# A change to a kernel

A Trainium2 kernel in Tile. Each change is traced through the code before it is run; then its result is given, and at the end why.

## The reference

~~~python
import numpy as np
import jax
import jax.numpy as jnp
def _softmax(x, axis=-1):
    return jax.nn.softmax(x, axis=axis)
def _gelu(x):
    return jax.nn.gelu(x, approximate=True)
def _silu(x):
    return jax.nn.silu(x)
def _sigmoid(x):
    return jax.nn.sigmoid(x)
def _layernorm(x, axis=-1, eps=1e-05):
    m = jnp.mean(x, axis=axis, keepdims=True)
    v = jnp.var(x, axis=axis, keepdims=True)
    return (x - m) / jnp.sqrt(v + eps)
def _scatter_add(tgt, idx, src, axis=0):
    return tgt.at[idx].add(src)
def _segment_sum(src, seg, n):
    return jax.ops.segment_sum(src, seg, n)
kernel_name = 'mk_cond_resid_d2_seqx_r2_4a87ed'
def setup_inputs(seed: int=0):
    np.random.seed(seed)
    _w = jnp.asarray
    def _rec_inputs():
        import jax
        import jax.numpy as jnp
        _rk = jax.random.key(seed)
        x = -0.000125 + 0.9999 * jax.random.normal(jax.random.fold_in(_rk, 1), (4, 1024, 512), jnp.float32)
        _lenS = 1024 - jax.random.randint(jax.random.fold_in(_rk, 7), (4,), 0, max(1, 1024 // 4) + 1, jnp.int32)
        _lenS2 = 1024 - jax.random.randint(jax.random.fold_in(_rk, 8), (4,), 0, max(1, 1024 // 4) + 1, jnp.int32)
        cond_1024 = 0.00513981 + 1.0024 * jax.random.normal(jax.random.fold_in(_rk, 11), (4, 512), jnp.float32)
        return (x, cond_1024)
    x, cond_1024 = _rec_inputs()
    def _L0_cond_setup():
        import jax, jax.numpy as jnp
        import numpy as np
        IN_FEATURES = 512
        OUT_FEATURES = 512
        BATCH = 32
        SEQ = 512
        EPS = 1e-08
        key = jax.random.key(seed)
        k1, k2, k3 = jax.random.split(key, 3)
        Efou = jax.random.normal(k1, (BATCH, SEQ, IN_FEATURES), dtype=jnp.float32)
        y = jax.random.normal(k2, (BATCH, IN_FEATURES), dtype=jnp.float32)
        weight = jax.random.normal(k3, (IN_FEATURES, OUT_FEATURES), dtype=jnp.float32)
        return {'Efou': Efou, 'y': y, 'weight': weight}
    _L0_cond_all = _L0_cond_setup()
    _L0_cond_in = {k: v for k, v in _L0_cond_all.items() if k in ('weight',)}
    del _L0_cond_all
    def _L1_cond_setup():
        import jax, jax.numpy as jnp
        import numpy as np
        D, HS, HE, E, K = (512, 1024, 512, 8, 2)
        B, T = (4, 512)
        N_SHARED = 1
        key = jax.random.key(seed)
        ks = jax.random.split(key, 9)
        g = lambda k, shape, s: jax.random.normal(k, shape, jnp.float32) * s
        return {'x': g(ks[0], (B, T, D), 1.0), 't_emb': g(ks[1], (B, D), 1.0), 'router_W': g(ks[2], (2 * D, E), 0.01), 'router_bias': jnp.zeros((E,), jnp.float32), 'w1': g(ks[3], (D, HS), 0.02), 'w3': g(ks[4], (D, HS), 0.02), 'w2': g(ks[5], (HS, D), 0.02), 'W1e': g(ks[6], (E, D, HE), 0.02), 'W2e': g(ks[7], (E, HE, D), 0.02)}
    _L1_cond_all = _L1_cond_setup()
    _L1_cond_in = {k: v for k, v in _L1_cond_all.items() if k in ('router_W', 'router_bias', 'w1', 'w3', 'w2', 'W1e', 'W2e')}
    del _L1_cond_all
    return {'x': x, 'cond_1024': cond_1024, 'L0_cond_weight': _L0_cond_in['weight'], 'L1_cond_router_W': _L1_cond_in['router_W'], 'L1_cond_router_bias': _L1_cond_in['router_bias'], 'L1_cond_w1': _L1_cond_in['w1'], 'L1_cond_w3': _L1_cond_in['w3'], 'L1_cond_w2': _L1_cond_in['w2'], 'L1_cond_W1e': _L1_cond_in['W1e'], 'L1_cond_W2e': _L1_cond_in['W2e']}
def reference(x, cond_1024, L0_cond_weight, L1_cond_router_W, L1_cond_router_bias, L1_cond_w1, L1_cond_w3, L1_cond_w2, L1_cond_W1e, L1_cond_W2e):
    import jax
    import jax.numpy as jnp
    def _L0_cond_ref(Efou, y, weight):
        import jax, jax.numpy as jnp
        import numpy as np
        IN_FEATURES = 512
        OUT_FEATURES = 512
        BATCH = 32
        SEQ = 512
        EPS = 1e-08
        scale = 1.0 / np.sqrt(np.float32(weight.shape[0]))
        ys = y * scale
        d = jax.lax.rsqrt(jnp.einsum('bi,io->bo', ys * ys, weight * weight) + EPS)
        out = jnp.einsum('bsi,io->bso', Efou * ys[:, None, :], weight) * d[:, None, :]
        return out
    def _L1_cond_ref(x, t_emb, router_W, router_bias, w1, w3, w2, W1e, W2e):
        import jax, jax.numpy as jnp
        import numpy as np
        D, HS, HE, E, K = (512, 1024, 512, 8, 2)
        B, T = (4, 512)
        N_SHARED = 1
        Bb, Tt, C = x.shape
        xf = x.reshape(-1, C)
        tf = jnp.broadcast_to(t_emb[:, None, :], (Bb, Tt, C)).reshape(-1, C)
        N = xf.shape[0]
        shared = jax.nn.silu(xf @ w1) * (xf @ w3) @ w2
        s = jax.nn.sigmoid((jnp.concatenate([xf, tf], axis=-1) @ router_W).astype(jnp.float32))
        sel_scores = s + router_bias
        _, topk_idx = jax.lax.top_k(sel_scores, K)
        s_sel = jnp.take_along_axis(s, topk_idx, axis=1)
        denom = s_sel.sum(axis=1, keepdims=True)
        gates = jnp.where(denom > 1e-09, s_sel / (denom + 1e-09), 1.0 / K).astype(x.dtype)
        combine = jnp.zeros((N, E), x.dtype).at[jnp.arange(N)[:, None], topk_idx].add(gates)
        h = jax.nn.gelu(jnp.einsum('nc,ech->enh', xf, W1e), approximate=False)
        y = jnp.einsum('enh,ehc->enc', h, W2e)
        routed = jnp.einsum('ne,enc->nc', combine, y)
        return ((shared + routed) / (N_SHARED + K)).reshape(Bb, Tt, C)
    x = x + _L0_cond_ref(x, cond_1024, L0_cond_weight)
    x = x + _L1_cond_ref(x, cond_1024, L1_cond_router_W, L1_cond_router_bias, L1_cond_w1, L1_cond_w3, L1_cond_w2, L1_cond_W1e, L1_cond_W2e)
    return x
_drawn_inputs = setup_inputs
def setup_inputs(seed=0):
    import zlib
    import numpy as np
    out = dict(_drawn_inputs(seed))
    spreads = {'L1_cond_router_bias': (0.0, 0.769)}
    factors = {'L1_cond_router_W': 19.985}
    for name, (base, spread) in spreads.items():
        noise = np.random.default_rng([zlib.crc32(name.encode()), seed]).standard_normal(out[name].shape)
        drawn = base * np.exp(spread * noise) if base else spread * noise
        out[name] = jnp.asarray(drawn.astype(out[name].dtype))
    for name, factor in factors.items():
        out[name] = (out[name] * factor).astype(out[name].dtype)
    return out
~~~

## The kernel

This version passes the check below. Parts that the changes do not touch are left out, as marked.

~~~python
import math
from contextlib import ExitStack
import concourse.bass as bass
import concourse.tile as tile
from concourse import mybir
from concourse._compat import with_exitstack
from concourse.bass import ds, ts
FP = mybir.dt.float32
I32 = mybir.dt.int32
U32 = mybir.dt.uint32
AF = mybir.ActivationFunctionType
ALU = mybir.AluOpType
AX = mybir.AxisListType
P = 128
Q = 32
TB = 512
GS = 256
# ... lines 18 to 20 left out
TAIL = 2
# ... lines 22 to 37 left out
):
    nc = tc.nc
    B, S, D = x.shape
    HS = w1.shape[1]
    E, _, HE = w1e.shape
    N = B * S
    KC = D // P
    NB = N // TB
    NS = TB // P
    NT = N // P
    BPB = S // TB
    HSC = HS // P
    HC = HE // P
    SUB = GS // P
    SEGS = GS // Q
    SURE = 2 * N // GS
    NSLOT = SURE + E - 1
    ROWS = NSLOT * GS
    LINES = ROWS // Q
    scale = 1.0 / math.sqrt(D)
    third = 1.0 / 3.0
    early = NB - TAIL
    x_f = x.rearrange("b s d -> (b s) d")
    out_f = out.rearrange("b s d -> (b s) d")
    ctx.enter_context(tc.manual_schedule())
    const = ctx.enter_context(tc.tile_pool(name="const", bufs=1))
    big_pool = ctx.enter_context(tc.tile_pool(name="big", bufs=1))
    keep = ctx.enter_context(tc.tile_pool(name="keep", bufs=1))
    shw = ctx.enter_context(tc.tile_pool(name="shw", bufs=1))
    dram = ctx.enter_context(tc.tile_pool(name="dram", bufs=1, space=bass.MemoryType.DRAM))
# ... lines 68 to 71 left out
    def bank_b(name):
        return ps_b.tile([P, TB], FP, tag="b", name=name)
    x1_d = dram.tile([N, D], FP, name="x1_d")
    ys_d = dram.tile([ROWS, D], FP, name="ys_d")
    base_d = dram.tile([early * TB, D], FP, name="base_d")
# ... lines 77 to 90 left out
    big = [big_pool.tile([P, KC, TB], FP, name=f"big{i}") for i in range(early)]
    PAIRS = early // 2
    idx = [const.tile([P, NT], I32, name=f"idx{i}") for i in range(2)]
    gate = [const.tile([P, NT], FP, name=f"gate{i}") for i in range(2)]
# ... lines 95 to 100 left out
    score = const.tile([P, NT, E], FP, name="score")
# ... lines 102 to 104 left out
    w2_sb = shw.tile([P, HSC, D], FP, name="w2_sb")
    SEG = TB // Q * P
    seg3 = shw.tile([P, 3 * SEG], FP, name="seg3")
    w0t = shw.tile([P, KC * D], FP, name="w0t")
    x1T6 = keep.tile([P, KC, TB], FP, name="x1T6")
    zeros = w0t[:, 3 * KC // 2 * TB // 2 :]
    lin_ctx = ctx.enter_context(ExitStack())
    lin0 = lin_ctx.enter_context(tc.tile_pool(name="lin0", bufs=1))
    late2 = lin_ctx.enter_context(tc.tile_pool(name="late2", bufs=2))
    lin = lin_ctx.enter_context(tc.tile_pool(name="lin", bufs=2))
    cond_sb = late2.tile([B, D], FP, tag="partial", name="cond_sb")
# ... lines 116 to 128 left out
    segs, xTs, x1T = {}, {}, {}
    HALF = TB // 2
    HU, KH, TH = HSC // 2, KC // 2, TB // 2
    def new_seg(blk):
        segs[blk] = seg3[:, ts((blk + 1) % 3, SEG)].rearrange("p (q c) -> p q c", c=P)
    def load_segments_part(eng, blk, lo, n, g):
        v = x_f[ds(blk * TB + lo, n)].rearrange("(q i) (g c) -> g i q c", i=Q, c=P)
        eng.dma_start(out=segs[blk][ts(g, Q), ds(lo // Q, n // Q)], in_=v[g])
    def load_x(eng, blk):
        new_seg(blk)
        for g in range(KC):
            load_segments_part(eng, blk, 0, TB, g)
    def load_w0(eng, g, lo, hi):
        v = w0.rearrange("(g k j) o -> g j k o", g=KC, k=KC)
        eng.dma_start(out=w0_sb[ts(g, Q), lo:hi, :], in_=v[g][:, lo:hi, :])
# ... lines 144 to 153 left out
    pz = bank_b("pz")
    for _ in range(WARM // 2):
# ... lines 156 to 158 left out
    nc.gpsimd.affine_select(
        out=ident4, in_=ident4, compare_op=ALU.not_equal, fill=1.0, base=0, pattern=[[-1, B]], channel_multiplier=1
# ... lines 161 to 164 left out
    for k in range(KC):
        nc.gpsimd.affine_select(
            out=fold[ts(k, Q)],
            in_=fold[ts(k, Q)],
            compare_op=ALU.not_equal,
            fill=1.0,
            base=0,
# ... lines 172 to 174 left out
    rows_to_features(nc.gpsimd, rw_sb, router_w[ds(D, D)])
    nc.gpsimd.memset(rw_pad, 0.0)
    rows_to_features(nc.gpsimd, rw_pad[:, :, :E], router_w[:D])
# ... lines 178 to 181 left out
    pc = bank_b("pc")
    for k in range(KC):
        nc.tensor.transpose(pc[:, ds(k * B, B)], cond_p[:, k], ident4)
    for _ in range(WARM - WARM // 2):
        nc.tensor.matmul(pz, lhsT=idle[:, :P], rhs=idle, start=True, stop=True)
    nc.vector.tensor_copy(condT, pc[:, : KC * B].rearrange("p (k b) -> p k b", b=B))
    nc.vector.tensor_scalar(ysT, condT, scale, None, ALU.mult)
    nc.vector.memset(ys2, 0.0)
    nc.vector.tensor_tensor(ys2[:, :, :B], ysT, ysT, ALU.mult)
    before = const.tile([P, P], FP, name="before")
    nc.gpsimd.memset(before, 0.0)
    nc.gpsimd.affine_select(
        out=before, in_=before, compare_op=ALU.is_ge, fill=1.0, base=0, pattern=[[-1, P]], channel_multiplier=1
    )
    falling = const.tile([P, NT, E], FP, name="falling")
    for e in range(E):
        nc.gpsimd.memset(falling[:, :, e : e + 1], float(E - e))
    steps = const.tile([P, NSLOT], FP, name="steps")
    nc.gpsimd.iota(steps, pattern=[[1, NSLOT]], base=0, channel_multiplier=0, allow_small_or_imprecise_dtypes=True)
    token = const.tile([P, NT], I32, name="token")
    nc.gpsimd.iota(token, pattern=[[P, NT]], base=0, channel_multiplier=1)
    part = const.tile([P, 1], FP, name="part")
    for g in range(KC):
        nc.gpsimd.memset(part[ts(g, Q)], float(g))
# ... lines 206 to 211 left out
    def modulate(wm, b, k):
        nc.vector.tensor_scalar(
# ... lines 214 to 217 left out
            ALU.mult,
        )
    def new_xT(blk):
        xTs[blk] = lin.tile([P, KC, TB], FP, tag="xT", name=f"xT{blk}")
    def turn_x(blk, k, lo=0, n=TB):
        nc.vector.transpose(xTs[blk][:, k, ds(lo, n)], segs[blk][:, ds(lo // Q, n // Q), ts(k, Q)])
    wms = {0: new_wm(0)}
    new_xT(0)
    for k in range(KC):
# ... lines 227 to 231 left out
        if k > 0:
            for g in range(KC):
# ... lines 234 to 236 left out
                else:
                    if g == 0:
                        new_seg(1)
                    load_segments_part(nc.scalar, 1, 0, TB, g)
    for k in range(KC):
        turn_x(0, k, HALF, HALF)
    for k in range(KC):
        nc.vector.tensor_tensor(
# ... lines 245 to 247 left out
            ALU.mult,
        )
    norm_part = late2.tile([P, TB], FP, tag="partial", name="norm_part")
    def norm_by_chunk():
        pn = bank_b("pn")
        for k in range(KC):
            nc.tensor.matmul(
                pn[ts(k, Q)],
# ... lines 256 to 262 left out
    def norm():
        pd = bank_b("pd")
        for oc in range(KC):
            nc.tensor.matmul(
                pd[:, ds(oc * B, B)], lhsT=norm_part[:, ts(oc, P)], rhs=fold[:, :B], start=True, stop=True
            )
        pt = bank_b("pt")
# ... lines 270 to 277 left out
        nc.vector.tensor_scalar(var, pd[:, : KC * B], EPS, None, ALU.add)
# ... lines 279 to 281 left out
        nc.vector.tensor_tensor(newt, dmod, dmod, ALU.mult)
        nc.vector.tensor_tensor(newt, newt, var, ALU.mult)
        nc.vector.tensor_scalar(newt, newt, -0.5, 1.5, ALU.mult, ALU.add)
        nc.vector.tensor_tensor(dmod, dmod, newt, ALU.mult)
        nc.vector.tensor_copy(t_logit, pt[:, : B * E].rearrange("p (b e) -> p b e", e=E))
    def residual(blk, oc, pa):
        b = blk // BPB
        nc.vector.scalar_tensor_tensor(
            x1T[blk][:, oc, :], pa, dmod[:, ds(oc * B + b, 1)], xTs[blk][:, oc, :], ALU.mult, ALU.add
        )
    def turn_back(blk, ks):
        if blk not in backs:
            backs[blk] = late2.tile([P, TB // Q, P], FP, tag="back", name=f"back{blk}")
        for k in ks:
            nc.vector.transpose(backs[blk][:, :, ts(k, Q)], x1T[blk][:, k, :])
        if ks[-1] == KC - 1:
            store_segments(nc.sync, x1_d[ts(blk, TB)], backs[blk])
    partial = {}
    def logits_by_chunk(blk):
        pq = bank_b(f"pq{blk}")
        for k in range(KC):
            nc.tensor.matmul(
                pq[ts(k, Q)],
# ... lines 305 to 310 left out
        partial[blk] = late2.tile([P, TB], FP, tag="partial", name=f"partial{blk}")
        nc.scalar.activation(partial[blk], pq, AF.Copy)
    prs = {}
    def fold_logits(blk, s):
        if s == 0:
            prs[blk] = bank_b(f"pr{blk}")
        nc.tensor.matmul(prs[blk][:, ds(s * E, E)], lhsT=partial[blk][:, ts(s, P)], rhs=fold, start=True, stop=True)
        if s == NS - 1:
            b = blk // BPB
            nc.vector.tensor_tensor(
                score[:, ts(blk, NS), :],
                prs[blk][:, : NS * E].rearrange("p (s e) -> p s e", e=E),
                t_logit[:, b : b + 1, :].to_broadcast([P, NS, E]),
                ALU.add,
            )
    LO, HI = slice(0, TH), slice(TH, TB)
    t_of = {}
    t_tiles = [w0t[:, : 3 * KH * TH]]
    def token_sums(blk):
# ... lines 330 to 332 left out
        t1, t2, t4 = (v[:, n] for n in range(3))
        sub = lambda o, i0, i1: nc.vector.tensor_tensor(o, i0, i1, ALU.subtract)
        sub(t1, b[:, k1, HI], b[:, k1, LO])
        sub(t2, b[:, k2, HI], t1)
        sub(b[:, k1, HI], b[:, k2, HI], b[:, k1, HI])
        sub(t4, b[:, k2, LO], t2)
        t_of[blk] = (t1, t2, b[:, k1, HI], t4)
    def s_views(i, u):
        n = KH * P
        return [seg3[:, ds(((u * 2 + i) * 3 + m) * n, n)].rearrange("p (k c) -> p k c", k=KH) for m in range(3)]
    def weight_sums(u, matrices=(0, 1)):
        for i in matrices:
            s1, s2, s4 = s_views(i, u)
            a11, a12, a21, a22 = (
                w13[i][:, k, ts(2 * u + m, P)] for m in range(2) for k in (slice(0, KH), slice(KH, KC))
            )
            nc.vector.tensor_tensor(s1, a21, a22, ALU.add)
            nc.vector.tensor_tensor(s2, s1, a11, ALU.subtract)
            nc.vector.tensor_tensor(a21, a11, a21, ALU.subtract)
            nc.vector.tensor_tensor(s4, a12, s2, ALU.subtract)
    backs = {}
    for blk in range(NB):
        b = blk // BPB
        if blk < early:
            x1T[blk] = big[blk]
        elif blk == early:
            x1T[blk] = x1T6
        else:
            x1T[blk] = lin0.tile([P, KC, TB], FP, tag="w0sq", name=f"x1T{blk}")
        pas = [bank_a(f"pl{blk}_{oc}") for oc in range(KC)]
        if 2 < blk + 2 < NB:
            load_x(nc.sync, blk + 2)
        def product(oc, k, lo=0, n=TB):
            nc.tensor.matmul(
                pas[oc][:, ds(lo, n)],
                lhsT=wms[b][:, k, oc, :],
                rhs=xTs[blk][:, k, ds(lo, n)],
# ... lines 370 to 385 left out
        elif blk + 1 < NB:
# ... lines 387 to 406 left out
                turn_back(blk, [oc])
        if blk == 1:
            rows_to_features(nc.sync, w13[0], w1)
        if blk == 2:
            rows_to_features(nc.sync, w13[1], w3)
        if blk == 4:
            nc.sync.dma_start(out=w2_sb, in_=w2.rearrange("(k p) d -> p k d", p=P))
        if blk == early - 1:
            weight_sums(0)
        if blk == early:
            token_sums(0)
    def wide(v):
# ... lines 419 to 429 stand in the diff
        later["h"] = [work.tile([P, 2 * TB], FP, name=f"h{i}") for i in range(2)]
        rt = rt_ctx.enter_context(tc.tile_pool(name="rt", bufs=1))
        for name in ("sel", "hit", "one", "two"):
            later[name] = rt.tile([P, NT, E], FP, name=name)
        for name in ("picked", "run"):
            later[name] = rt.tile([P, E, NT], FP, name=name)
        for name in ("top", "den", "live", "half"):
            later[name] = rt.tile([P, NT], FP, name=name)
        for name in ("cnt", "shift", "ns", "upto"):
            later[name] = rt.tile([P, E], FP, name=name)
        later["last"] = rt.tile([P, E + 1], FP, name="last")
        later["full"] = rt.tile([P, E, N // GS], FP, name="full")
        later["edge"] = rt.tile([P, N // GS], FP, name="edge")
        later["own"] = rt.tile([P, NSLOT, E], FP, name="own")
        later["ownf"] = rt.tile([P, NSLOT], FP, name="ownf")
        later["high"] = [rt.tile([P, NT], I32, name=f"high{i}") for i in range(2)]
        later["low"] = [rt.tile([P, NT], I32, name=f"low{i}") for i in range(2)]
# ... lines 447 to 450 left out
    def pick(onehot):
# ... lines 452 to 454 left out
        nc.vector.tensor_tensor(hit, hit, falling, ALU.mult)
        nc.vector.tensor_reduce(top, hit, AX.X, ALU.max)
        nc.vector.tensor_tensor(onehot, falling, wide(top), ALU.is_equal)
    def pick_first():
        nc.vector.tensor_tensor(later["sel"], score, bias_sb.unsqueeze(1).to_broadcast([P, NT, E]), ALU.add)
        pick(later["one"])
    def pick_second():
        one, two, sel = later["one"], later["two"], later["sel"]
        nc.vector.scalar_tensor_tensor(sel, one, LOWEST, sel, ALU.mult, ALU.add)
        pick(two)
    def count():
        one, two, picked, run, last, cnt = (later[n] for n in ("one", "two", "picked", "run", "last", "cnt"))
        nc.vector.tensor_tensor(picked.rearrange("p e t -> p t e"), one, two, ALU.add)
        nc.vector.tensor_tensor_scan(
            run.rearrange("p e t -> p (e t)"), ones, picked.rearrange("p e t -> p (e t)"), 0.0, ALU.mult, ALU.add
        )
        nc.vector.memset(last[:, 0:1], 0.0)
        nc.vector.tensor_copy(last[:, 1:].unsqueeze(2), run[:, :, NT - 1 : NT])
        nc.vector.tensor_tensor(cnt, last[:, 1:], last[:, :E], ALU.subtract)
    def across():
# ... lines 475 to 477 left out
        nc.tensor.matmul(pp[:, ds(E, E)], lhsT=ones[:, :P], rhs=later["cnt"], start=True, stop=True)
    def slots_of_experts():
        pp, cnt, shift, last, edge, full, ns, upto, own, ownf = (
            later[n] for n in ("pp", "cnt", "shift", "last", "edge", "full", "ns", "upto", "own", "ownf")
        )
        nc.vector.tensor_tensor(shift, pp[:, :E], last[:, :E], ALU.subtract)
        nc.vector.tensor_copy(cnt, pp[:, ds(E, E)])
        nc.vector.tensor_scalar(edge, steps[:, : N // GS], float(GS), None, ALU.mult)
        nc.vector.tensor_tensor(
            full,
            cnt.unsqueeze(2).to_broadcast([P, E, N // GS]),
            edge.unsqueeze(1).to_broadcast([P, E, N // GS]),
            ALU.is_gt,
        )
        nc.vector.tensor_reduce(ns, full, AX.X, ALU.add)
        nc.vector.tensor_tensor_scan(upto, ones[:, :E], ns, 0.0, ALU.mult, ALU.add)
# ... lines 494 to 499 left out
        nc.vector.tensor_reduce(ownf, own, AX.X, ALU.add)
        nc.vector.tensor_scalar(owner, ownf[0:1, :], float(E - 1), None, ALU.min)
        nc.vector.tensor_scalar(spare, upto[0:1, E - 1 : E], float(SURE), None, ALU.subtract)
    def positions():
# ... lines 504 to 506 left out
        nc.vector.tensor_tensor(upto, upto, ns, ALU.subtract)
        nc.vector.scalar_tensor_tensor(shift, upto, float(GS), shift, ALU.mult, ALU.add)
        nc.vector.tensor_tensor(run, run, picked, ALU.subtract)
        nc.vector.tensor_tensor(run, run, shift.unsqueeze(2).to_broadcast([P, E, NT]), ALU.add)
        for onehot, i in ((later["one"], 0), (later["two"], 1)):
            nc.vector.tensor_tensor(hit, onehot, run.rearrange("p e t -> p t e"), ALU.mult)
            nc.vector.tensor_reduce(top, hit, AX.X, ALU.add)
# ... lines 514 to 518 left out
    def gates():
        hit, den, live, top, half = (later[n] for n in ("hit", "den", "live", "top", "half"))
        for onehot, g in ((later["one"], gate[0]), (later["two"], gate[1])):
            nc.vector.tensor_tensor(hit, onehot, score, ALU.mult)
            nc.vector.tensor_reduce(g, hit, AX.X, ALU.add)
        nc.vector.tensor_tensor(den, gate[0], gate[1], ALU.add)
        nc.vector.tensor_scalar(live, den, DENOM_MIN, None, ALU.is_gt)
        nc.vector.tensor_scalar(den, den, DENOM_MIN, None, ALU.add)
        nc.vector.reciprocal(top, den)
        nc.vector.tensor_tensor(top, top, live, ALU.mult)
        nc.vector.tensor_scalar(half, live, -0.5, 0.5, ALU.mult, ALU.add)
        for g in gate:
            nc.vector.tensor_tensor(g, g, top, ALU.mult)
            nc.vector.tensor_tensor(g, g, half, ALU.add)
            nc.vector.tensor_scalar(g, g, third, None, ALU.mult)
# ... lines 534 to 536 left out
    def scatter(first, n):
        part_ = slice(first, first + n)
        for i in range(2):
            nc.vector.scalar_tensor_tensor(
# ... lines 541 to 544 left out
                ALU.mult,
                ALU.add,
            )
        for t in range(first, first + n):
            for i in range(2):
# ... lines 550 to 554 left out
                    bounds_check=ROWS - 1,
                )
                for other in scatters:
                    tc.declare_no_dep(ins.ins, other.ins, reason="positions are distinct")
                scatters.append(ins)
    def read_tokens():
        raw = later["toks_raw"]
        v = tok_d.rearrange("(i l) o -> i (l o)", i=Q)
        for g in range(KC):
            nc.sync.dma_start(out=raw[ts(g, Q)], in_=v)
    def segment_index(lo, hi):
        nc.vector.tensor_scalar(toks[:, lo:hi], later["toks_raw"][:, lo:hi], float(KC), part, ALU.mult, ALU.add)
    pumps, passed = {}, []
# ... lines 568 to 580 stand in the diff
            self.blk, self.u = blk, u
            self.seven = False
        def product(self, out, i, n, start):
            blk, u = self.blk, self.u
            b = x1T[blk]
            k1, k2 = slice(0, KH), slice(KH, KC)
            c1, c2 = ts(2 * u, P), ts(2 * u + 1, P)
            w = w13[i]
            if n == 1:
                lhs, rhs = w[:, k1, c1], b[:, k1, LO]
            elif n == 2:
                lhs, rhs = w[:, k2, c1], b[:, k2, LO]
            else:
                t1, t2, t3, t4 = t_of[blk]
                s1, s2, s4 = s_views(i, u)
                lhs, rhs = {
                    3: (s4, b[:, k2, HI]),
                    4: (w[:, k2, c2], t4),
                    5: (s1, t1),
                    6: (s2, t2),
                    7: (w[:, k1, c2], t3),
                }[n]
            for k in range(KH):
                nc.tensor.matmul(
# ... lines 605 to 609 left out
                    skip_group_check=not start,
                )
        def begin(self):
            blk, u = self.blk, self.u
            self.chain = [bank_a(f"ch{i}_{blk}_{u}") for i in range(2)]
            self.other = [bank_a(f"ot{i}_{blk}_{u}") for i in range(2)]
            for i in range(2):
                self.product(self.chain[i][:, LO], i, 1, True)
            for i in range(2):
                self.product(self.other[i][:, LO], i, 2, True)
        def sevens(self):
            for i in range(2):
                self.product(self.other[i][:, HI], i, 7, True)
            self.seven = True
        def evict(self, m, cols):
            for c, p in zip(self.c, self.chain):
                nc.scalar.activation(c[:, m, cols], p[:, LO], AF.Copy)
        def add(self, half, m, cols):
            for c, p in zip(self.c, self.other):
                nc.vector.tensor_tensor(c[:, m, cols], p[:, half], c[:, m, cols], ALU.add)
# ... lines 630 to 635 stand in the diff
                if not self.seven:
                    self.product(self.other[i][:, HI], i, 7, True)
# ... lines 638 to 670 stand in the diff
                self.py[blk] = [bank_b(f"ps{blk}_{s}") for s in range(NS)]
            for s in range(NS):
                nc.tensor.matmul(
                    self.py[blk][s],
                    lhsT=self.h[:, m, ts(s, P)],
                    rhs=w2_sb[:, hc, :],
# ... lines 677 to 696 stand in the diff
        va = w1e.rearrange("e (g k j) h -> e g j k h", g=KC, k=KC, j=Q)
        for g in range(KC):
            nc.sync.dma_start(out=weights[j][0][ts(g, Q)], in_=va[ds(ev, 1), g][0])
    def fetch_second(j):
        ev = expert(j)
        nc.sync.dma_start(out=weights[j][1], in_=w2e.rearrange("e (k p) d -> e p k d", p=P)[ds(ev, 1)][0])
    def fetch_weights(j):
        fetch_first(j)
        fetch_second(j)
    def gather_early(j, lo, n):
        segment_index(j * SEGS + lo, j * SEGS + lo + n)
        gather_rows(j, lo, n)
    def gather_rows(j, lo=0, n=SEGS):
# ... lines 710 to 720 left out
    def turn_rows(j):
        xg[j] = later["xg"][j % 2]
        for k in range(KC):
            nc.vector.transpose(xg[j][:, k, :], rows[j][:, :, ts(k, Q)])
    class Slot:
# ... lines 726 to 730 left out
        def stage1(self, c):
            j = self.j
            per = TB // GS
            i = c % per
            if i == 0:
                self.ph = ps_a.tile([P, per, GS], FP, tag="a", name=f"ph{j}_{c}")
            for k in range(KC):
                nc.tensor.matmul(
                    self.ph[:, i],
                    lhsT=weights[j][0][:, k, ts(c, P)],
                    rhs=xg[j][:, k, :],
                    start=(k == 0),
                    stop=(k == KC - 1),
                )
# ... lines 745 to 751 stand in the diff
                turn_rows(self.j + 1)
            if self.j + 3 < self.end:
                gather_rows(self.j + 3)
            self.blocks()
            self.row_sum()
            parts[1]()
            self.stage1(2)
            parts[2]()
            self.weight_sums()
            self.stage1(3)
            parts[3]()
            if self.j + 3 < self.end:
                fetch_first(self.j + 3)
            task(2 * self.at)
            task(2 * self.at + 1)
        def blocks(self):
            k1, k2 = slice(0, HC // 2), slice(HC // 2, HC)
            t1, t2 = slice(0, P), slice(P, GS)
            h, w = self.h, weights[self.j][1]
            self.a11, self.a12, self.a21, self.a22 = h[:, k1, t1], h[:, k2, t1], h[:, k1, t2], h[:, k2, t2]
            self.b11, self.b12, self.b21, self.b22 = w[:, k1, LO], w[:, k1, HI], w[:, k2, LO], w[:, k2, HI]
            g = later["g"].rearrange("p (n k t) -> p n k t", k=HC // 2, t=P)
            self.s1, self.s2, self.s4, self.s3 = (g[:, n] for n in range(4))
            v = t_tiles[0].rearrange("p (n k t) -> p n k t", n=3, k=HC // 2)
            self.t1, self.t2, self.t4 = (v[:, n] for n in range(3))
        def row_sum(self):
            nc.vector.tensor_tensor(self.s3, self.a11, self.a21, ALU.subtract)
        def weight_sums(self):
            nc.vector.tensor_tensor(self.t1, self.b12, self.b11, ALU.subtract)
            nc.vector.tensor_tensor(self.t2, self.b22, self.t1, ALU.subtract)
            nc.vector.tensor_tensor(self.b12, self.b22, self.b12, ALU.subtract)
        def other_sums(self):
            nc.vector.tensor_tensor(self.t4, self.b21, self.t2, ALU.subtract)
            nc.vector.tensor_tensor(self.s1, self.a21, self.a22, ALU.add)
            nc.vector.tensor_tensor(self.s2, self.s1, self.a11, ALU.subtract)
            nc.vector.tensor_tensor(self.s4, self.a12, self.s2, ALU.subtract)
        def product(self, out, a, b, start):
            for k in range(HC // 2):
                nc.tensor.matmul(
                    out,
                    lhsT=a[:, k, :],
                    rhs=b[:, k, :],
                    start=start and k == 0,
                    stop=k == HC // 2 - 1,
                    skip_group_check=not start,
                )
        def evict(self, r, cols):
            nc.scalar.activation(self.r[r][:, cols], self.chain[:, LO], AF.Copy)
# ... lines 800 to 809 stand in the diff
            self.evict(0, LO)
            self.product(self.other[:, LO], self.a12, self.b21, True)
            self.product(self.other[:, HI], self.s3, self.b12, True)
            self.add(0, LO, LO)
        def part1(self):
            self.product(self.chain[:, LO], self.s2, self.t2, False)
            self.evict(1, LO)
        def part2(self):
            self.product(self.chain[:, LO], self.s1, self.t1, False)
            self.evict(1, HI)
            self.add(1, HI, HI)
        def part3(self):
            j = self.j
            self.product(self.chain[:, LO], self.s4, self.b22, False)
# ... lines 824 to 838 stand in the diff
            at = later["addr"][i][:, t : t + 1]
            nc.vector.tensor_copy(at, idx[i][:, t : t + 1])
            nc.gpsimd.indirect_dma_start(
                out=picks[t][i],
                out_offset=None,
                in_=ys_d,
                in_offset=bass.IndirectOffsetOnAxis(ap=at.bitcast(U32), axis=0),
                bounds_check=ROWS - 1,
# ... lines 847 to 855 stand in the diff
        xg0 = slot.tile([P, KC, GS], FP, name="xg0")
        xg1 = t_tiles[1][:, : KC * GS].rearrange("p (k t) -> p k t", k=KC)
        later["xg"] = [xg0, xg1]
        later["segs"] = slot.tile([P, 3 * SEGS, P], FP, name="xsegs")
        later["xseg"] = [later["segs"][:, ts(i, SEGS), :] for i in range(3)]
# ... lines 861 to 870 stand in the diff
    units += [Shared(blk, u) for blk in range(early, NB) for u in range(HU)]
    for i, unit in enumerate(units):
        unit.at = i
    tasks = {i: [] for i in range(2 * len(units))}
    def run_tasks(i):
        for task in tasks[i]:
            task()
    def clear_rows(i):
        nc.scalar.dma_start(out=ys_d[ds(SURE * GS + i * P, P)], in_=zeros)
    for u, work in (
        (6 * HU + 2, [lambda: nc.vector.memset(zeros, 0.0)]),
        (2, [sigmoid, pick_first]),
        (3, [pick_second, count]),
# ... lines 884 to 897 stand in the diff
        tasks[u] += work
    for u in range(1, HU):
        for i in range(2):
            tasks[2 * u - 2 + i].append(lambda u=u, i=i: weight_sums(u, (i,)))
    for i in range((NSLOT - SURE) * SUB):
        tasks[6 * HU + 4 + i].append(lambda i=i: clear_rows(i))
    for i in range(6):
        tasks[6 * HU + 4 + 2 * i].append(lambda i=i: gather_early(i // 2, i % 2 * SEGS // 2, SEGS // 2))
    for i in range(NT // 2):
# ... lines 907 to 919 stand in the diff
    logits_by_chunk(NB - 1)
    units[0].sevens()
    for s in range(NS):
        fold_logits(NB - 1, s)
    open_pools()
    prev = None
    for u, unit in enumerate(units):
        if u == late:
            for n in tc.Switch(later["spare"], E):
                prev.end = SURE + n
                last = prev
                for j in range(SURE, SURE + n):
                    slot = Slot(j)
                    slot.at, slot.end = prev.at + 1 + j - SURE, SURE + n
# ... lines 934 to 952 stand in the diff
    "L0_cond_weight",
    "L1_cond_router_W",
    "L1_cond_router_bias",
    "L1_cond_w1",
    "L1_cond_w3",
    "L1_cond_w2",
    "L1_cond_W1e",
    "L1_cond_W2e",
]
_OUTS = [((4, 1024, 512), "float32")]
def kernel(**inputs):
    import numpy as _np
# ... lines 965 to 970 left out
    for name in _INS:
        a = _np.ascontiguousarray(inputs[name])
        arrays[f"in_{name}_dram"] = a
        args.append(nc.dram_tensor(f"in_{name}_dram", a.shape, _mybir.dt.from_np(a.dtype), kind="ExternalInput").ap())
    for i, (shape, dtype) in enumerate(_OUTS):
        dt = _mybir.dt.from_np(_np.dtype(dtype))
        args.append(nc.dram_tensor(f"out_{i}_dram", shape, dt, kind="ExternalOutput").ap())
# ... lines 978 to 982 left out
~~~

## The check

Each version is built for the chip and then run in the instruction-level simulator with its race detector on. The run must end, and the outputs must be finite and agree with the reference within bounds. A version can fail by a data race, a semaphore race, a deadlock, NaN or inf, wrong values, a read of memory that it has not written, or a refusal by the build. The simulator fills memory that was never written with NaN and refuses most reads of bytes that still belong to an earlier tile. Tile gives a tile its slot at its first write; tiles of one tag take their slots in the order in which the code first writes them, while other ready work may be reordered; a deadlock over slots is found when the kernel is built. The race detector takes semaphore waits and drains, with what follows from them, as order. Queue order serves between TensorE's matmuls and transposes, except in the row-tile case below; on another engine it does not order a compute instruction's write after an earlier compute instruction's read, whatever the distance. It also counts as data races, when nothing orders them, two engines on one PSUM bank and 32-partition quadrant, reads included; two matmuls from different row tiles of one tiling mode into one bank and quadrant; and two Pool instructions in which different Q7 cores both read or both write the same 16 partitions, the cores being counted from each operand's start partition. A wait on an engine's compute instruction covers its earlier compute instructions. Most reads of SBUF or PSUM bytes last written under another tensor's name are refused, padding included.

## Change 1, to the kernel above

~~~diff
--- before.py
+++ after.py
@@ -419,11 +419,16 @@
         return v.unsqueeze(2).to_broadcast([P, NT, E])
     later = {}
     rt_ctx = ctx.enter_context(ExitStack())
-    def row_tile(name):
-        return later["row"].tile([P, D], FP, tag="row", name=name)
+    def pair_tile(name):
+        return later["row"].tile([P, 2, D], FP, tag="row", name=name)
     def open_pools():
         lin_ctx.close()
-        later["row"] = ctx.enter_context(tc.tile_pool(name="row", bufs=15))
+        later["row"] = ctx.enter_context(tc.tile_pool(name="row", bufs=6))
+        sums = ctx.enter_context(tc.tile_pool(name="sums", bufs=1))
+        hs = sums.tile([P, 3 * TH], FP, name="hs")
+        more = sums.tile([P, 3 * TH], FP, name="more")
+        later["hs"] = [hs[:, ts(n, TH)] for n in range(3)]
+        later["more"] = [more[:, ts(n, TH)] for n in range(3)] + [falling.rearrange("p t e -> p (t e)")]
         work = ctx.enter_context(tc.tile_pool(name="work", bufs=1))
         t_tiles.append(work.tile([P, 3 * KH * TH], FP, name="t1"))
         later["g"] = work.tile([P, 2 * TB], FP, name="g")
@@ -568,13 +573,32 @@
     def pump():
         if not passed:
             return
-        for work in pumps.get(passed[0], []):
-            work()
+        for works in pumps.get(passed[0], ()):
+            for work in works:
+                work()
         passed[0] += 1
-    held = {}
-    def fetch_row(t, rows_d):
-        held[t] = row_tile(f"row{t}")
-        nc.sync.dma_start(out=held[t], in_=rows_d[ts(t, P)])
+    held, base = {}, {}
+    def as_pair(rows_d, first):
+        return rows_d[ds(first, 2 * P)].rearrange("(s p) d -> p s d", p=P)
+    def fetch_pairs(blk, tiles=None):
+        base[blk] = tiles or [pair_tile(f"base{blk}_{m}") for m in range(2)]
+        for m, r in enumerate(base[blk]):
+            nc.sync.dma_start(out=r, in_=as_pair(x1_d, blk * TB + m * TH))
+    out_map = {}
+    def out_tiles(u):
+        return out_map[u]
+    def out_sums(u, home):
+        tiles = [home.rearrange("p k (n d) -> p (k n) d", d=TH)[:, n] for n in range(8)] + later["more"]
+        t1, t2, t4 = out_map[u] = tiles[3 * u : 3 * u + 3]
+        b1, b2 = w2_sb[:, 2 * u, :], w2_sb[:, 2 * u + 1, :]
+        b11, b12, b21, b22 = b1[:, LO], b1[:, HI], b2[:, LO], b2[:, HI]
+        if u not in summed:
+            nc.vector.tensor_tensor(b12, b22, b12, ALU.subtract)
+            summed.add(u)
+        nc.vector.tensor_tensor(t2, b12, b11, ALU.add)
+        nc.vector.tensor_tensor(t1, b22, t2, ALU.subtract)
+        nc.vector.tensor_tensor(t4, b21, t2, ALU.subtract)
+    summed = set()
     class Shared:
         py = {}
         def __init__(self, blk, u):
@@ -630,6 +654,8 @@
         def rest(self, prev, task):
             g, h = self.c = [t.rearrange("p (m t) -> p m t", m=2) for t in (later["g"], later["h"][self.at % 2])]
             self.h = h
+            none = (lambda: None, lambda: None)
+            parts = prev.parts() if prev is not None else [none] * 4
             self.evict(0, LO)
             for i in range(2):
                 self.product(self.chain[i][:, LO], i, 6, False)
@@ -638,33 +664,95 @@
             self.add(LO, 0, LO)
             pump()
             self.evict(1, LO)
+            mm, drain = parts[0]
+            mm()
+            drain()
             for i in range(2):
                 self.product(self.chain[i][:, LO], i, 5, False)
             self.evict(1, HI)
-            if prev is not None:
-                prev.second(0)
+            mm, drain = parts[1]
+            mm()
             self.add(HI, 1, HI)
+            drain()
             pump()
             for i in range(2):
                 self.product(self.chain[i][:, LO], i, 3, False)
             nc.scalar.activation(g[:, 0, HI], self.chain[0][:, LO], AF.Silu)
             nc.scalar.activation(g[:, 0, LO], g[:, 0, LO], AF.Silu)
+            mm, drain = parts[2]
+            mm()
             nc.vector.tensor_tensor(h[:, 0, HI], g[:, 0, HI], self.chain[1][:, LO], ALU.mult)
             nc.vector.tensor_tensor(h[:, 0, LO], g[:, 0, LO], h[:, 0, LO], ALU.mult)
+            drain()
             task(2 * self.at)
             pump()
-            if prev is not None:
-                prev.second(1)
             for i in range(2):
                 self.product(self.other[i][:, HI], i, 4, False)
+            mm, drain = parts[3]
+            mm()
             self.add(HI, 1, LO)
             nc.scalar.activation(g[:, 1, :], g[:, 1, :], AF.Silu)
+            drain()
             nc.vector.tensor_tensor(h[:, 1, :], g[:, 1, :], h[:, 1, :], ALU.mult)
+            if self.blk > 0:
+                self.hidden_sums()
             task(2 * self.at + 1)
             pump()
+        def hidden_sums(self):
+            s1, s2, s4 = later["hs"]
+            h = self.h
+            a11, a12, a21, a22 = h[:, 0, LO], h[:, 1, LO], h[:, 0, HI], h[:, 1, HI]
+            nc.vector.tensor_tensor(s1, a21, a22, ALU.add)
+            nc.vector.tensor_tensor(s2, s1, a11, ALU.subtract)
+            nc.vector.tensor_tensor(a21, a11, a21, ALU.subtract)
+            nc.vector.tensor_tensor(s4, a12, s2, ALU.subtract)
         def parts(self):
-            return [lambda: self.second(0), lambda: None, lambda: self.second(1), lambda: None]
-        def second(self, m):
+            if self.blk == 0:
+                none = lambda: None
+                return [(none, none), (lambda: self.plain(0), none), (lambda: self.plain(1), none), (none, none)]
+            return [(lambda i=i: self.seconds(i), lambda i=i: self.drain(i)) for i in range(4)]
+        def seconds(self, part):
+            blk, u, h = self.blk, self.u, self.h
+            if part == 0:
+                self.bank2 = [bank_b(f"s{n}_{blk}_{u}").rearrange("p (s d) -> p s d", s=2) for n in "abc"]
+            chain, two, seven = self.bank2
+            a11, a12, a21, a22 = h[:, 0, LO], h[:, 1, LO], h[:, 0, HI], h[:, 1, HI]
+            b1, b2 = w2_sb[:, 2 * u, :], w2_sb[:, 2 * u + 1, :]
+            s1, s2, s4 = later["hs"]
+            t1, t2, t4 = out_tiles(u)
+            for out, a, b, start in (
+                [(chain, a11, b1[:, LO], True), (two, a12, b2[:, LO], True)],
+                [(seven, a21, b1[:, HI], True), (chain, s2, t2, False)],
+                [(chain, s1, t1, False)],
+                [(chain, s4, b2[:, HI], False), (seven, a22, t4, False)],
+            )[part]:
+                for s in range(2):
+                    nc.tensor.matmul(
+                        out[:, s],
+                        lhsT=a[:, ts(s, P)],
+                        rhs=b,
+                        start=start and s == 0,
+                        stop=True,
+                        skip_group_check=not (start and s == 0),
+                    )
+        def drain(self, part):
+            blk = self.blk
+            chain, two, seven = self.bank2
+            for bank, m, half in (
+                [(chain, 0, LO), (two, 0, LO)],
+                [(seven, 1, HI), (chain, 1, LO)],
+                [(chain, 1, HI)],
+                [(chain, 0, HI), (seven, 1, LO)],
+            )[part]:
+                r = base[blk][m][:, :, half]
+                nc.vector.scalar_tensor_tensor(r, bank, third, r, ALU.mult, ALU.add)
+            if part == 3 and self.u == HU - 1:
+                self.store()
+        def store(self):
+            blk = self.blk
+            for m, r in enumerate(base[blk]):
+                nc.sync.dma_start(out=as_pair(base_d if blk < early else out_f, blk * TB + m * TH), in_=r)
+        def plain(self, m):
             blk, u = self.blk, self.u
             hc = 2 * u + m
             if hc == 0:
@@ -677,20 +765,14 @@
                     start=(hc == 0),
                     stop=(hc == HSC - 1),
                 )
-            if blk < early and HSC - 1 > hc >= HSC - 1 - NS:
-                fetch_row(blk * NS + hc - (HSC - 1 - NS), x1_d)
             if hc == HSC - 1:
                 for s in range(NS):
-                    t = blk * NS + s
-                    r = held.pop(t)
+                    r = base[blk][s // 2][:, s % 2]
                     nc.vector.scalar_tensor_tensor(r, self.py[blk][s], third, r, ALU.mult, ALU.add)
-                    if blk < early:
-                        nc.scalar.dma_start(out=base_d[ts(t, P)], in_=r)
-                    else:
-                        nc.sync.dma_start(out=out_f[ts(t, P)], in_=r)
+                self.store()
     weights, rows, xg = {}, {}, {}
     def expert(j):
-        weights[j] = (big[j % PAIRS * 2], big[j % PAIRS * 2 + 1])
+        weights[j] = ((big[2], big[3]), (big[4], big[5]), (big[1], big[0]))[j % PAIRS]
         return nc.values_load(owner[0:1, j : j + 1], engines=[mybir.EngineType.SP], min_val=0, max_val=E - 1)
     def fetch_first(j):
         ev = expert(j)
@@ -745,7 +827,7 @@
             if i == per - 1:
                 nc.scalar.activation(self.h[:, ds(c - i, per), :], self.ph, AF.Gelu)
         def rest(self, prev, task):
-            parts = prev.parts()
+            parts = [lambda mm=mm, drain=drain: (mm(), drain()) for mm, drain in prev.parts()]
             parts[0]()
             self.stage1(1)
             if self.j + 1 < self.end:
@@ -800,10 +882,11 @@
         def add(self, r, cols, half):
             nc.vector.tensor_tensor(self.r[r][:, cols], self.other[:, half], self.r[r][:, cols], ALU.add)
         def parts(self):
-            return [self.part0, self.part1, self.part2, self.part3]
+            return [(part, lambda: None) for part in (self.part0, self.part1, self.part2, self.part3)]
         def part0(self):
             j = self.j
-            self.r = [row_tile(f"yr{j}_{s}") for s in range(SUB)]
+            self.pair = pair_tile(f"yr{j}")
+            self.r = [self.pair[:, s] for s in range(SUB)]
             self.chain, self.other = bank_b(f"yc{j}"), bank_b(f"yo{j}")
             self.other_sums()
             self.product(self.chain[:, LO], self.a11, self.b11, True)
@@ -824,15 +907,19 @@
             self.evict(0, HI)
             self.product(self.other[:, HI], self.a22, self.t4, False)
             self.add(1, LO, HI)
-            for s in range(SUB):
-                nc.scalar.dma_start(out=ys_d[ds(j * GS + s * P, P)], in_=self.r[s])
+            nc.scalar.dma_start(out=as_pair(ys_d, j * GS), in_=self.pair)
             if j + 3 < self.end:
                 fetch_second(j + 3)
     picks = {}
     order = []
     def gather_picks(t):
-        fetch_row(t, base_d if t < early * NS else x1_d)
-        spot = len(order) % 10 * 2
+        if t < early * NS and t % 2 == 0:
+            pair = pair_tile(f"sum{t}")
+            nc.sync.dma_start(out=pair, in_=as_pair(base_d, t * P))
+            held[t // 2] = pair
+        elif t >= early * NS:
+            held[t // 2] = base[t // NS][t % NS // 2]
+        spot = len(order) % 8 * 2
         order.append(t)
         picks[t] = [big[1 + (spot + i) // KC][:, (spot + i) % KC, :] for i in range(2)]
         for i in range(2):
@@ -847,9 +934,10 @@
             )
     def add_picks(t):
         for i, y in enumerate(picks.pop(t)):
-            nc.vector.scalar_tensor_tensor(held[t], y, gate[i][:, t : t + 1], held[t], ALU.mult, ALU.add)
-        if t < early * NS:
-            nc.sync.dma_start(out=out_f[ts(t, P)], in_=held.pop(t))
+            r = held[t // 2][:, t % 2]
+            nc.vector.scalar_tensor_tensor(r, y, gate[i][:, t : t + 1], r, ALU.mult, ALU.add)
+        if t < early * NS and t % 2 == 1:
+            nc.sync.dma_start(out=as_pair(out_f, (t - 1) * P), in_=held.pop(t // 2))
     def open_slot_pools():
         rt_ctx.close()
         slot = ctx.enter_context(tc.tile_pool(name="slot", bufs=1))
@@ -861,10 +949,13 @@
     last_blk = NB - 1
     def reload_last():
         load_segments(nc.sync, later["segs"][:, : TB // Q, :], x1_d[ts(last_blk, TB)])
+    def spare_pair(i):
+        return later["segs"].rearrange("p q c -> p (q c)")[:, ts(i, 2 * D)].rearrange("p (s d) -> p s d", s=2)
     def turn_last():
         x1T[last_blk] = big[0]
         for k in range(KC):
             nc.vector.transpose(big[0][:, k, :], later["segs"][:, : TB // Q, ts(k, Q)])
+        fetch_pairs(last_blk, [spare_pair(m) for m in range(2)])
     units = [Shared(blk, u) for blk in range(early) for u in range(HU)]
     units += [Slot(j) for j in range(SURE)]
     late = len(units)
@@ -884,14 +975,17 @@
         (5, [across, slots_of_experts]),
         (6, [positions, halves]),
         (7, [gates, load_spare]),
-        (6 * HU, [lambda: fetch_weights(0)]),
+        (8 * HU + 1, [lambda: fetch_weights(0)]),
         (6 * HU + 2, [read_tokens]),
         (6 * HU + 4, [open_slot_pools]),
         (10 * HU + 3, [lambda: segment_index(3 * SEGS, LINES)]),
-        (8 * HU + 2, [lambda: fetch_weights(1)]),
+        (10 * HU + 1, [lambda: fetch_first(1)]),
+        (10 * HU + 4, [lambda: fetch_first(2)]),
         (10 * HU + 4, [lambda: turn_rows(0)]),
-        (2 * early * HU, [lambda: fetch_weights(2)]),
-        (2 * late, [reload_last]),
+        (2 * early * HU, [lambda: fetch_second(1), lambda: fetch_second(2)]),
+        (2 * late, [reload_last, lambda: out_sums(0, big[5])]),
+        (2 * late + 1, [lambda: out_sums(1, big[5])]),
+        (2 * late + 3, [lambda: out_sums(2, big[5])]),
         (2 * late + 2, [turn_last]),
         (2 * late + 5, [lambda: token_sums(last_blk)]),
     ):
@@ -907,13 +1001,17 @@
         tasks[7 + i].append(lambda i=i: scatter(2 * i, 2))
     for blk in range(1, early):
         tasks[2 * blk * HU - 3].append(lambda blk=blk: token_sums(blk))
+    for blk in range(early):
+        tasks[2 * blk * HU].append(lambda blk=blk: fetch_pairs(blk))
+    for u in range(HU):
+        tasks[2 * HU + 2 * u].append(lambda u=u: out_sums(u, big[0]))
     mine = list(range(early * NS))
-    mine = [early * NS + i for i in range(NS)] + mine[: len(mine) // 2] + list(range(NT - NS, NT)) + mine[len(mine) // 2 :]
+    mine = [early * NS + i for i in range(NS)] + mine[:-NS] + list(range(NT - NS, NT)) + mine[-NS:]
     points = 4 * TAIL * HU
     for i, t in enumerate(mine):
         p = i * (points - 7) // len(mine)
-        pumps.setdefault(p, []).append(lambda t=t: gather_picks(t))
-        pumps.setdefault(p + 6, []).insert(0, lambda t=t: add_picks(t))
+        pumps.setdefault(p, ([], []))[1].append(lambda t=t: gather_picks(t))
+        pumps.setdefault(p + 6, ([], []))[0].append(lambda t=t: add_picks(t))
     for s in range(NS):
         fold_logits(NB - 2, s)
     units[0].begin()
@@ -934,19 +1032,22 @@
                     slot.begin()
                     slot.rest(last, lambda i: None)
                     last = slot
-                for part in last.parts():
-                    part()
+                for mm, drain in last.parts():
+                    mm()
+                    drain()
             prev = None
         if u > 0:
             unit.begin()
         if u == late:
             passed.append(0)
+            fetch_pairs(early, [spare_pair(2), pair_tile("base1")])
             token_sums(early)
             unit.sevens()
         unit.rest(prev, run_tasks)
         prev = unit
-    prev.second(0)
-    prev.second(1)
+    for mm, drain in prev.parts():
+        mm()
+        drain()
 _INS = [
     "x",
     "cond_1024",
~~~

### Trace

1. The hunks, in order.
 - Pools: tag "row" goes from 15 x [P,512] to 6 x [P,2,512]. New pool "sums" holds `hs` and `more`, [P,768] each. `later["more"]` also takes in `falling`.
 - `pump` reads two lists per point. New `fetch_pairs`, `as_pair`, `out_sums`.
 - `Shared.rest` interleaves four (mm, drain) parts. New `hidden_sums`, `seconds` (three "b" banks), `drain`, `store`, `plain`.
 - `expert` remaps `big`. Slot results sit in one pair tile.
 - `gather_picks` uses 8 spots and pairs. `spare_pair` views `segs`. Task times, `mine` order and the tail loops change.

2. Space. Old row: 15 x 2048 = 30720 bytes per partition. New: 6 x 4096 + 2 x 3072 = 30720. There is no growth.

3. Constants: NB=8, early=6, HU=4, NS=4, KH=2, TH=256, SURE=32, late=24+32=56. `out_sums` slices 8 views of 256 from home (4x512) plus 3 plus `falling` (NT*E = 32*8 = 256 columns), so 12 = 3*HU. u=3 takes `more[1]`, `more[2]`, `falling`; u=2 takes home 6, 7 and `more[0]`.

4. Is `falling` still needed when overwritten? Its printed readers are in `pick`, at tasks 2 and 3; `out_sums(3)` is at task 2*HU+6 = 14. Closed for the printed lines.

5. Algebra of the weights. b12' = b22-b12, t2 = b12'+b11 = b22-b12+b11, t1 = b22-t2 = b12-b11, t4 = b21-t2. A second call skips the in-place step through `summed`, and t2 still reads b12'. These are the forms of `Slot.weight_sums` and, for t4, `Slot.other_sums`.

6. Algebra of the products. `hidden_sums` leaves s1=a21+a22, s2=s1-a11, a21:=a11-a21, s4=a12-s2. Let U1 = a11b11+s2t2.
 - (0,LO) gets a11b11 + a12b21.
 - (1,HI) gets s3·b12', then U1+s1t1.
 - (1,LO) gets U1, then s3·b12' + a22t4.
 - (0,HI) gets U1+s1t1+s4b22.
 These are the four blocks of the product, matching the Slot parts. Token half m and row group s map through `as_pair` to token blk*512+m*256+s*128+p, agreeing with `lhsT=a[:, ts(s, P)]`. The values are right.

7. Does block 0 meet altered `w2_sb`? `plain` for unit 3 runs in unit 4, parts 1 and 2, before `task(8)`, and reads chunks 6 and 7. `out_sums(0)` at task 8 alters chunk 0; chunk 6 is altered at task 14. Closed by `mm, drain = parts[2]` standing before `task(2 * self.at)`. The first `seconds` (unit 4, u=0) runs in unit 5, after task 8; unit 7's runs in unit 8, after task 14.

8. PSUM flags. For a starting product, s=0 has start and s=1 has not. The Trainium skill's PSUM page states that a first matmul clears the bits of the whole 2 KiB bank in the quadrants it writes, so s=1 overwrites columns 256..511 and later calls add. No second start falls in that bank while its sum is open: chain, two and seven are separate banks. All operands span 128 partitions, so no row tiles arise.

9. Banks and reads between accumulations. `drain(1)` reads chain and seven, and later matmuls add to them. Tile records these accesses on the same tiles and adds waits in both directions. `py` needs four live "b" banks in the passing code, so three fit; each new bank waits only on drains written earlier. GpSimd does not touch them.

10. `hs` has one copy. Unit i writes it at the end of its `rest`, after all four parts of unit i-1; unit i's parts run in i+1. `h` alternates by `self.at % 2`. A trip at unit 24: `Slot.rest` runs mm and drain of unit 23, and part 3 with u=3 stores block 5 to `base_d`. Closed.

11. `big` lifetimes.
 - `out_sums(0, big[0])` at task 8: block 0's last product is in unit 3.
 - weights 0, big[2]/big[3], at task 33 (unit 16): blocks 2 and 3 end at unit 15.
 - `fetch_first(1)`, big[4], at 41 (unit 20): block 4 ends at 19.
 - `fetch_first(2)`, big[1], at 44.
 - `fetch_second(1)` and `(2)`, big[5] and big[0], at 48 (unit 24): block 5's products end at 23, and the home tiles' last readers (u=2 of block 5) run in unit 23.
 Slot 1 sums its second weights in unit 25. Each j uses a distinct pair modulo 3. Closed.

12. Tail `big`. `turn_last` takes big[0]; picks have spots 0..15, hence big[1]..big[4]; home is big[5]. u=0 is rebuilt at task 112 (unit 56) for `seconds` in 57, u=1 at 113 for 58, u=2 at 115 (unit 57) for 59. u=3 lives in `more`, untouched. No overlap.

13. Pumps. Four pumps per unit over eight units give points 0..31. p = i*25//32: i=0 -> 0, i=16 -> 12, i=31 -> 24, whose add is at 30. Spot reuse: p(i+8) >= p(i)+6, and adds come first in a point, so a spot is read before the gather overwrites it.

14. Could "row" deadlock? Pair i is live from the even gather to the odd add. At most 8 tiles are outstanding, straddling 5 pairs when the window begins on an odd tile. `base1` makes 6, equal to bufs. A strict rotation would make `sum10` (i=14, point 10) wait for `base1`, stored at unit 60 after point 16. Tile allocates from a free pool. The old code agrees: its sixteenth row, at point 11, passed while four block-6 rows were held until unit 60. During early blocks at most four pairs are live. Closed, with no spare slot.

15. Pair order. `mine` is 24..27, 0..19, 28..31, 20..23; evens precede odds, and add lists now append. So `held[t // 2]` exists at the odd tile and is popped after its add. t=28 is i=24, point 18 (unit 60); `base[7]` is set at task 114 (unit 57). Its adds are at 24..27, before the final store; those of 24..27 are at 6..8, before block 6's store in unit 60.

16. `segs`: 3072 columns make three 1024-column pairs. Reload uses 0..2047; `spare_pair(2)` is 2048..3071, filled after the Switch. `fetch_pairs(last_blk, ...)` follows the transposes that read 0..2047, and Tile orders the overwrite. The tile name stays the same.

17. Operands: `r` [P,2,256] in SBUF with `bank` [P,2,256] in PSUM gives VectorE only one PSUM input. DMAs touch SBUF and DRAM only, with partitions in dim 0. The pair's slices are [P,256] for evict and add. The final loops unpack (mm, drain) everywhere `parts` is used, and `none` supplies four pairs.

18. Weighing. No printed line yields a stale read, unordered access or slot cycle. The riskiest access is the sixth live "row" tile, closed by adds preceding gathers in each point and by the free-pool allocation. Next is the start=False write at s=1, closed by the bank-wide clear. Forecast: the version passes.

Verdict before the run: it passes the check (chance of passing: 86 in 100).

### Result

The version passed the check. It also gave the right result on a Trainium2 chip.

## Why change 1 passed

A near version gave wrong values:

~~~text
output 0 (4, 1024, 512): relative error 2.146e-02 (under 2e-2 is asked for); farthest at (1, 325, 242): 0.9512120485305786 for 1.369578242301941
~~~

From that version to this one:

~~~diff
--- before.py
+++ after.py
@@ -729,5 +729,10 @@
                 for s in range(2):
                     nc.tensor.matmul(
-                        out[:, s], lhsT=a[:, ts(s, P)], rhs=b, start=start, stop=True, skip_group_check=not start
+                        out[:, s],
+                        lhsT=a[:, ts(s, P)],
+                        rhs=b,
+                        start=start and s == 0,
+                        stop=True,
+                        skip_group_check=not (start and s == 0),
                     )
         def drain(self, part):
~~~

The easiest place to break is the `seconds` loop. It puts two token groups, `out[:, 0]` and `out[:, 1]`, into one PSUM bank and keeps adding to them over later parts. `start=start and s == 0` keeps it right. By the Trainium skill's PSUM page, a first matmul clears the written-bits of the whole 2 KiB bank in the quadrants it writes, not the data. The next matmul without that flag overwrites wherever a bit is clear.

With `start=start`, as in the near version, the s=1 matmul cleared the bits that s=0 had just set. In `chain`, the s=0 product s2·t2 then replaced a11·b11. In `seven`, a22·t4 replaced s3·b12'. `two` is never added to again, so it was unharmed, and the (0, LO) block stayed right.

The message fits. Output (1, 325, 242) lies in block 2. Token 325 is row 69 of half m=1, so s=0, and column 242 is in `LO`. That block takes U1 from `chain` and the final `seven`, so it loses both terms. The values are finite, at relative error 2.146e-02.

With the flag on s=0 alone, s=1 finds its bits clear and overwrites, and later products add in both groups. The rule comes from the skill page; the message agrees with it.

The trace in hindsight. The forecast was right. Step 8 decided it: it named the bank-wide clear and closed it by the flag on s=0 alone. Step 6 supplies the algebra that the flag protects. 

The result settles three doubts. Step 14 rested on Tile reusing any free "row" slot; the build found no deadlock. Step 4 covered only printed readers of `falling`; the right values show no harmful unprinted one. Step 9 inferred room for three "b" banks from the four `py` banks, the pool size being left out; they fit.

To carry over. When several column groups of one PSUM bank and quadrant are open at once and are accumulated over later matmuls, check that only the first of their matmuls issued there carries the start flag, since a second start on other columns makes the first group's next add an overwrite.
